# A change to a kernel

A Trainium2 kernel in raw Bass. Each change is traced through the code before it is run; then its result is given, and at the end why.

## The inputs

From the reference program:

~~~python
kernel_name = 'mk_macaron_d2_jaxref_r8_5c5668'
~~~

The reference program's inputs, by name, type and shape:

~~~text
L0_attn_x: float32 [4, 512, 128]
L0_attn_W_q: float32 [1024, 128]
L0_attn_W_k: float32 [1024, 128]
L0_attn_W_v: float32 [1024, 128]
L0_attn_W_o: float32 [128, 1024]
L0_ffn_Wg: float32 [128, 8]
L0_ffn_bg: float32 [8]
L0_ffn_W1: float32 [8, 128, 512]
L0_ffn_b1: float32 [8, 512]
L0_ffn_W2: float32 [8, 512, 128]
L0_ffn_b2: float32 [8, 128]
L1_attn_W_Q: float32 [128, 128]
L1_attn_W_K: float32 [128, 128]
L1_attn_W_V: float32 [128, 128]
L1_attn_W_K_prime: float32 [128, 128]
L1_attn_W_O: float32 [128, 128]
L1_attn_alpha: float32 []
L1_ffn_Wqkv: float32 [6, 128, 3072]
L1_ffn_q_scale: float32 [6, 64]
L1_ffn_k_scale: float32 [6, 64]
L1_ffn_Wo: float32 [6, 1024, 128]
L1_ffn_ln_g: float32 [6, 128]
L1_ffn_ln_b: float32 [6, 128]
L1_ffn_W1: float32 [6, 128, 682]
L1_ffn_b1: float32 [6, 682]
L1_ffn_W2: float32 [6, 341, 128]
L1_ffn_b2: float32 [6, 128]
~~~

## The kernel

This version passes the check below. Parts that the changes do not touch are left out, as marked.

~~~python
from contextlib import ExitStack
import numpy as np
import concourse.bass as bass
from concourse import mybir
ALU = mybir.AluOpType
ACT = mybir.ActivationFunctionType
AX_X = mybir.AxisListType.X
F32 = mybir.dt.float32
BF16 = mybir.dt.bfloat16
P = 128
D = 128
SEQS, T = 4, 512
TILES = T // P
# ... lines 14 to 18 left out
DEPTH, HEADS, DH, WINDOW = 6, 16, 64, 32
INNER = HEADS * DH
# ... lines 21 to 62 left out
def layernorm_block(nc, M, src, dst, name, shifted=None):
    WIDE = 32
    with ExitStack() as ctx:
# ... lines 66 to 75 left out
        def _(pe):
# ... lines 77 to 85 left out
            for s in range(SEQS):
                for i in range(TILES):
                    c = s * TILES + i
                    mm = pe.matmul(RSTD[s][:, i * P:(i + 1) * P], rstd[:, c:c + 1].broadcast_to([P, P]),
# ... lines 90 to 119 left out
def expert_block(nc, M, W, name, layers):
# ... lines 121 to 125 left out
    with ExitStack() as ctx:
# ... lines 127 to 163 left out
        def _(sp):
# ... lines 165 to 169 left out
            def load_spread(e, s):
                sp.dma_start(spread[:, e % 2, seq(s)], gates[e:e + 1, seq(s)].broadcast_to([P, T])) \
# ... lines 172 to 192 left out
        def _(pe):
            def first(i):
# ... lines 195 to 217 left out
            for i in range(LAG):
                first(i)
# ... lines 220 to 222 left out
            for i in range(LAG, UNITS):
                first(i)
# ... lines 225 to 428 left out
def local_transformer_block(nc, M, W, name):
    TS = SEQS * TILES
    CREDIT = 4
    KEPT = 3
    with ExitStack() as ctx:
# ... lines 434 to 455 left out
        wq_loaded, wk_loaded, wv_loaded, wo_loaded, w1_loaded, w2_loaded, scales_loaded = (
            sem(n) for n in ("wq_loaded", "wk_loaded", "wv_loaded", "wo_loaded", "w1_loaded", "w2_loaded", "scales_loaded"))
        gate_bias_loaded, lin_bias_loaded, norm_loaded = (
            sem(n) for n in ("gate_bias_loaded", "lin_bias_loaded", "norm_loaded"))
        tables_ready, cleared, x_added = (
            sem(n) for n in ("tables_ready", "cleared", "x_added"))
# ... lines 462 to 471 left out
        scales = sb("scales", [P, 4, DH])
        rot = sb("rot", [P, 4, TILES, DH])
# ... lines 474 to 477 left out
        qk_q, qk_k = (sb(n, [P, PAIRS, 2, DH]) for n in ("qk_q", "qk_k"))
# ... lines 479 to 493 left out
        heads = lambda a: a.rearrange("p (h d) -> p h d", d=DH)
        by_pair = lambda a: a.rearrange("p (c q d) -> p c q d", c=2, d=DH)
        pair_major = lambda a: a.rearrange("p q c d -> p c q d")
        spread_heads = lambda a, n: a.rearrange("p (c q o) -> p c q o", c=2, o=1).broadcast_to([P, 2, PAIRS, n])
        def upto(L, t, m=1):
            return L * (TS * m) + (t + 1 + CREDIT) * m
        def upto_seq(L, s, m=1):
# ... lines 501 to 507 left out
        def _(sp):
            def load_scales(L):
                sp.dma_start(scales[:, :, :],
                             W["scales"][ds(L, 1), :].broadcast_to([P, 4 * DH]).rearrange("p (a d) -> p a d", d=DH)
                             ).then_inc(scales_loaded, 16)
# ... lines 513 to 521 left out
            def load_values(L, t):
                i, b = t % TILES, (L * TS + t) % KEPT
# ... lines 524 to 554 left out
            def step(L, n, live, later):
# ... lines 556 to 558 left out
                if n == 1 and live(n):
                    sp.wait_ge(tables_ready, L * 4 + 4)
# ... lines 561 to 570 left out
            for n in range(TS):
                step(0, n, lambda t: t >= 0, False)
            for L in range(1, DEPTH):
                for n in range(TS):
                    step(L, n, lambda t: True, True)
            sp.wait_ge(wk_loaded, DEPTH * 16)
            sp.wait_ge(wq_loaded, DEPTH * 16)
            sp.wait_ge(wv_loaded, DEPTH * 16)
            sp.wait_ge(scales_loaded, (DEPTH + 1) * 16)
        @block.tensor
        def _(pe):
# ... lines 582 to 636 left out
            def scores(L, t):
                i = t % TILES
                pe.wait_ge(qT_ready, upto(L, t))
                for c in range(2):
                    pe.matmul(M.bank[YB + c], M.ident16[:, :],
                              M.mask[:, int(i > 0), :].rearrange("p (o k) -> p o k", o=1).broadcast_to([P, PAIRS, 2 * WINDOW]),
# ... lines 643 to 659 left out
            def values(L, t, follows):
                i, b = t % TILES, (L * TS + t) % KEPT
# ... lines 662 to 706 left out
            def spread(L, t):
# ... lines 708 to 710 left out
                for i in range(TILES):
                    mm = pe.matmul(M.bank[FB][:, i * P:(i + 1) * P], rstd[:, i:i + 1].broadcast_to([P, P]), M.ident[:, :],
# ... lines 713 to 785 left out
            for n in range(TS):
                step(0, n, lambda t: t >= 0)
            for L in range(1, DEPTH):
                for n in range(TS):
                    step(L, n, lambda t: True)
            for n in range(9):
                step(DEPTH, n, lambda t: t < 0)
        @block.scalar
        def _(act):
# ... lines 795 to 810 left out
            def copy_v(L, t):
                act.wait_ge(v_full, upto(L, t))
                before = t - 2 if t >= 2 else t - 2 + TS
                if L or t >= 2:
                    act.wait_ge(v2_loaded[before % TILES], v2_count(L if t >= 2 else L - 1, before))
                act.activation(V[:, (L * TS + t) % KEPT, :, :].rearrange("p c n -> p (c n)"), Y_, ACT.Copy).then_inc(v_ready, 1)
# ... lines 817 to 849 left out
            def step(L, n, live):
# ... lines 851 to 863 left out
                    gelu(L, n - 7, 1)
                if live(n - 8) and lasts(n - 8):
                    gelu(L, n - 8, 2)
                if live(n):
                    copy_v(L, n)
                    square_q(L, n)
                if live(n - 6) and lasts(n - 6):
                    affine(L, n - 6)
                if live(n - 1):
                    copy_k(L, n - 1)
                    copy_q(L, n - 1)
                if n % TILES == 1 and L < DEPTH:
                    after, s = divmod(n // TILES + 1, SEQS)
                    if L + after < DEPTH:
                        round_tokens(L + after, s)
            round_tokens(0, 0)
            for n in range(TS):
                step(0, n, lambda t: t >= 0)
            for L in range(1, DEPTH):
                for n in range(TS):
                    step(L, n, lambda t: True)
            for n in range(9):
                step(DEPTH, n, lambda t: t < 0)
        @block.gpsimd
        def _(pool):
            for one in (tq_full, tk_full, q_full, k_full, v_full, y_full, s_full, pt_full, pv_full, q_ready, k_ready,
                        mean_full, var_full, spread_full, ffn_full, rstd_ready):
                pool.sem_inc(one, CREDIT)
            pool.sem_inc(gate_full, CREDIT * FBLK)
            pool.sem_inc(lin_full, CREDIT * FBLK)
            def load_parts(L, k, loaded):
                slot = 3 if k == 1 and L % 2 else k
                pool.dma_start(w_hl[:, slot, :, :], M.parted[L, :, k, :, :]).then_inc(loaded, 16)
            load_parts(0, 1, wk_loaded)
            load_parts(0, 2, wv_loaded)
            load_parts(0, 0, wq_loaded)
            pool.memset(kT[:, :, 0:WINDOW], 0.0).then_inc(cleared, 1)
            pool.memset(V2[:, :, 0, :], 0.0).then_inc(cleared, 1)
            pool.memset(minus_half[:, :], -0.5).then_inc(cleared, 1)
            pool.wait_ge(cleared, 3)
            def root(L, t):
                step = L * (TS * 9) + t * 9
                pool.wait_ge(guess_ready, upto(L, t))
                pool.tensor_tensor(rt[:, :], rn[:, :], rn[:, :], ALU.mult).then_inc(root_step, 1)
                pool.wait_ge(root_step, step + 1)
                pool.tensor_tensor(rt[:, :], rt[:, :], ssq[:, :], ALU.mult).then_inc(root_step, 1)
                pool.wait_ge(root_step, step + 2)
                pool.sem_inc(pool_passed, 1)
                pool.tensor_scalar(ru[:, :], rt[:, :], 0.375, -1.25, ALU.mult, ALU.add).then_inc(root_step, 1)
                pool.wait_ge(root_step, step + 3)
                pool.tensor_tensor(ru[:, :], ru[:, :], rt[:, :], ALU.mult).then_inc(root_step, 1)
                pool.wait_ge(root_step, step + 4)
                pool.sem_inc(pool_passed, 1)
                pool.tensor_scalar(ru[:, :], ru[:, :], 1.875, None, ALU.add).then_inc(root_step, 1)
                pool.wait_ge(root_step, step + 5)
                pool.tensor_tensor(rn[:, :], rn[:, :], ru[:, :], ALU.mult).then_inc(root_step, 1)
                pool.wait_ge(root_step, step + 6)
                pool.tensor_tensor(rt[:, :], rn[:, :], rn[:, :], ALU.mult).then_inc(root_step, 1)
                pool.wait_ge(root_step, step + 7)
                pool.tensor_tensor(rt[:, :], rt[:, :], ssq[:, :], ALU.mult).then_inc(root_step, 1)
                pool.wait_ge(root_step, step + 8)
                pool.sem_inc(pool_passed, 1)
                pool.tensor_scalar(rt[:, :], rt[:, :], -0.5, 1.5, ALU.mult, ALU.add).then_inc(root_step, 1)
                pool.wait_ge(root_step, step + 9)
                pool.tensor_tensor(rn[:, :], rn[:, :], rt[:, :], ALU.mult).then_inc(root_ready, 1)
            def total_of(L, t, rotated, rc, rs, added):
                pool.wait_ge(rotated, upto(L, t))
                pool.tensor_tensor(rc, rc, rs[:, :], ALU.add).then_inc(added, 1)
            def scaled(L, t, added, turned, rc, a, out, ready):
                pool.wait_ge(root_ready, L * TS + (t + 1))
                pool.wait_ge(added, L * TS + (t + 1))
                pool.wait_ge(turned, upto(L, t - 1))
                pool.tensor_tensor(pair_major(out[:, :, :, :]), by_pair(rc), spread_heads(rn[:, a:a + HEADS], DH),
                                   ALU.mult).then_inc(ready, 1)
            def rest_of_tokens(L, s):
                pool.wait_ge(z_cut, L * SEQS + s + 1)
                if L * SEQS + s >= 2:
                    pool.wait_ge(q_full, upto(L, (s - 1) * TILES - 1))
                pool.tensor_tensor(z_lo[:, s % 2, :], zs[:, s, 0:T], z_bits[:, :], ALU.subtract).then_inc(z_split, 1)
            def normalise(L, t):
# ... lines 944 to 949 stand in the diff
                pool.wait_ge(var_ready, upto_seq(L, s))
                pool.tensor_tensor(rstd[:, :], var[:, :], minus_half[:, 0:TILES], ALU.pow).then_inc(rstd_step, 1)
                pool.wait_ge(rstd_step, step + 1)
                pool.tensor_tensor(vt[:, :], rstd[:, :], rstd[:, :], ALU.mult).then_inc(rstd_step, 1)
                pool.wait_ge(rstd_step, step + 2)
                pool.tensor_tensor(vt[:, :], vt[:, :], var[:, :], ALU.mult).then_inc(rstd_step, 1)
                pool.wait_ge(rstd_step, step + 3)
                pool.sem_inc(pool_passed, 1)
                pool.tensor_scalar(vt[:, :], vt[:, :], -0.5, 1.5, ALU.mult, ALU.add).then_inc(rstd_step, 1)
                pool.wait_ge(rstd_step, step + 4)
                pool.tensor_tensor(rstd[:, :], rstd[:, :], vt[:, :], ALU.mult).then_inc(rstd_ready, 1)
            def step(L, n, live):
                if n == 0 and 0 < L < DEPTH:
                    pool.wait_ge(q_full, upto(L, -1))
                    load_parts(L, 0, wq_loaded)
                if live(n - 1):
                    root(L, n - 1)
                if n == TS // 2 and L + 1 < DEPTH:
                    pool.wait_ge(k_full, upto(L, -1))
                    load_parts(L + 1, 1, wk_loaded)
                if live(n - 1):
# ... lines 971 to 976 stand in the diff
                if live(n - 2):
# ... lines 978 to 983 stand in the diff
                        rest_of_tokens(L + after, s)
                if live(n - 5) and lasts(n - 5):
                    deviation(L, n - 5)
            rest_of_tokens(0, 0)
            for n in range(TS):
                step(0, n, lambda t: t >= 0)
            for L in range(1, DEPTH):
                for n in range(TS):
                    step(L, n, lambda t: True)
            for n in range(5):
                step(DEPTH, n, lambda t: t < 0)
        @block.vector
        def _(dve):
            for one in (q_rotated, z_attn, max_ready, e_ready, k_rotated, p_summed, recip_ready, p_ready, q_totalled, k_totalled,
# ... lines 998 to 1010 stand in the diff
                    dve.wait_ge(z_high, L * SEQS + s)
                    dve.wait_ge(z_split, L * SEQS + s)
                dve.tensor_scalar(z_bits[:, :].bitcast(I32), zs[:, s, 0:T].bitcast(I32), LOW_BITS, None,
                                  ALU.bitwise_and).then_inc(z_cut, 1)
            def by_cosine(L, t, c, squared, bank, rc, ready, before):
                dve.wait_ge(squared, upto(L, t))
                dve.wait_ge(ready, upto(L, t - before))
                dve.tensor_tensor(heads(rc), heads(bank),
                                  rot[:, c, t % TILES, :].rearrange("p (o d) -> p o d", o=1).broadcast_to([P, HEADS, DH]),
                                  ALU.mult)
            def total_squares(L, t, a, totalled):
                dve.tensor_reduce(ssq[:, a:a + HEADS], heads(sq[:, :]), AX_X, ALU.add).then_inc(totalled, 1)
            def floored(L, t):
                dve.wait_ge(k_totalled, upto(L, t))
                dve.wait_ge(q_totalled, upto(L, t))
                dve.tensor_scalar(ssq[:, :], ssq[:, :], 1e-24, None, ALU.max).then_inc(floor_ready, 1)
            def guess(L, t):
                dve.wait_ge(floor_ready, upto(L, t))
                dve.tensor_scalar(rn[:, :].bitcast(I32), ssq[:, :].bitcast(I32), -0.5, float(0x5F3759DF), ALU.mult,
                                  ALU.add).then_inc(guess_ready, 1)
            def by_sine(L, t, c, bank, rs, rotated):
                dve.tensor_tensor(
                    rs[:, :].rearrange("p (h a d) -> p h a d", a=2, d=DH // 2),
                    bank.rearrange("p (h a d) -> p h a d", a=2, d=DH // 2)[:, :, ::-1, :],
                    rot[:, c, t % TILES, :].rearrange("p (o a d) -> p o a d", o=1, a=2).broadcast_to([P, HEADS, 2, DH // 2]),
                    ALU.mult).then_inc(rotated, 1)
            def maximum(L, t):
                dve.wait_ge(s_full, upto(L, t))
                dve.tensor_reduce(negmax[:, :], Y_.rearrange("p (h k) -> p h k", k=2 * WINDOW), AX_X, ALU.max,
                                  negate=True).then_inc(max_ready, 1)
            def subtract(L, t):
                dve.wait_ge(max_ready, upto(L, t))
                dve.tensor_tensor(pair_major(prob[:, :, :, :]), by_pair(Y_), spread_heads(negmax[:, :], 2 * WINDOW),
                                  ALU.add).then_inc(e_ready, 1)
            def sum_probs(L, t):
                dve.wait_ge(exp_done, upto(L, t))
                dve.tensor_reduce(total[:, :].rearrange("p (c q) -> p c q", c=2), pair_major(prob[:, :, :, :]), AX_X,
                                  ALU.add).then_inc(p_summed, 1)
            def invert(L, t):
                dve.wait_ge(p_summed, upto(L, t))
                dve.reciprocal(recip[:, :], total[:, :]).then_inc(recip_ready, 1)
            def add_attention(L, t):
                s, i = t // TILES % SEQS, t % TILES
                dve.wait_ge(y_full, upto(L, t))
                dve.tensor_tensor(zs[0:64, s, i * P:(i + 1) * P], zs[0:64, s, i * P:(i + 1) * P],
                                  M.bank[ZB][0:64, 0:P], ALU.add)
                dve.tensor_tensor(zs[64:P, s, i * P + 1:(i + 1) * P + 1], zs[64:P, s, i * P + 1:(i + 1) * P + 1],
                                  M.bank[ZB][64:P, 0:P], ALU.add).then_inc(z_attn, 1)
            def centre(L, t):
                s = t // TILES
                dve.wait_ge(mean_full, upto_seq(L, s))
                dve.tensor_tensor(xc[:, :], zs[:, s % SEQS, 0:T], M.bank[ZB], ALU.subtract).then_inc(centred, 1)
            def take_variance(L, t):
                dve.wait_ge(var_full, upto_seq(L, t // TILES))
                dve.tensor_scalar(var[:, :], M.bank[ZB].rearrange("p (i n) -> p i n", n=P)[:, :, 0], LN_EPS, None, ALU.add).then_inc(var_ready, 1)
            def rescale(L, t):
                dve.wait_ge(spread_full, upto_seq(L, t // TILES))
                dve.tensor_tensor(xn[:, :], xc[:, :], M.bank[FB], ALU.mult).then_inc(xn_scaled, 1)
            def hidden(L, t, k):
                if k == 0 and t == TILES - 1:
                    dve.wait_ge(lin_bias_loaded, L * 16 + 16)
                dve.wait_ge(lin_full, upto_seq(L, t // TILES, FBLK) - (FBLK - 1 - k))
                bank = FB if k == 2 else ZB
                dve.scalar_tensor_tensor(out=gg[0:blk(k), k, :], in0=M.bank[bank][0:blk(k), :], scalar=vec[0:blk(k), k:k + 1],
                                         in1=gg[0:blk(k), k, :], op0=ALU.add, op1=ALU.mult).then_inc(hid_ready, 1)
            def add_ffn(L, t):
                s = t // TILES
                r = s % SEQS
                dve.wait_ge(ffn_full, upto_seq(L, s))
                dve.scalar_tensor_tensor(out=zs[0:64, r, 0:T], in0=M.bank[ZB][0:64, :],
                                         scalar=vec[0:64, FBLK:FBLK + 1], in1=zs[0:64, r, 0:T],
                                         op0=ALU.add, op1=ALU.add)
                dve.scalar_tensor_tensor(out=zs[64:P, r, 1:T + 1], in0=M.bank[ZB][64:P, :],
                                         scalar=vec[64:P, FBLK:FBLK + 1], in1=zs[64:P, r, 1:T + 1],
# ... lines 1085 to 1092 stand in the diff
                    total_squares(L, n, HEADS, k_totalled)
                    if n or L:
                        dve.wait_ge(k_added, L * TS + n)
                    by_sine(L, n, 3, X_, rs_k, k_rotated)
                if live(n - 9) and lasts(n - 9):
                    hidden(L, n - 9, 2)
                if live(n - 4):
                    add_attention(L, n - 4)
                if live(n - 6) and lasts(n - 6):
                    rescale(L, n - 6)
                if live(n - 2):
                    sum_probs(L, n - 2)
                    invert(L, n - 2)
                if live(n - 5) and lasts(n - 5):
                    take_variance(L, n - 5)
# ... lines 1108 to 1113 stand in the diff
                    hidden(L, n - 7, 0)
                if live(n - 4) and lasts(n - 4):
                    centre(L, n - 4)
                if live(n):
                    floored(L, n)
                    guess(L, n)
                if live(n - 9) and lasts(n - 9):
                    add_ffn(L, n - 9)
                if live(n):
                    by_sine(L, n, 1, W_, rs_q, q_rotated)
                if live(n - 1):
                    maximum(L, n - 1)
                    subtract(L, n - 1)
                if n % TILES == 0 and L < DEPTH:
                    after, s = divmod(n // TILES + 1, SEQS)
                    if L + after < DEPTH:
                        cut_tokens(L + after, s)
            cut_tokens(0, 0)
            for n in range(TS):
                step(0, n, lambda t: t >= 0)
            for L in range(1, DEPTH):
                for n in range(TS):
                    step(L, n, lambda t: True)
            for n in range(9):
                step(DEPTH, n, lambda t: t < 0)
            dve.wait_ge(z_ffn, upto_seq(DEPTH, -1))
            x_out = M.x[:, :].rearrange("p (s n) -> p s n", n=T)
            dve.scalar_tensor_tensor(out=x_out[0:64], in0=zs[0:64, :, 0:T], scalar=0.5, in1=x_out[0:64],
                                     op0=ALU.mult, op1=ALU.add)
            dve.scalar_tensor_tensor(out=x_out[64:P], in0=zs[64:P, :, 1:T + 1], scalar=0.5, in1=x_out[64:P],
                                     op0=ALU.mult, op1=ALU.add).then_inc(x_added, 1)
def full_attention_block(nc, M, W):
    GROUPS = 4 * SEQS
    SLOTS = 16
    CUT, TURN, LATER, VALUES, SUMS, BACK, OUT = 16, 18, 20, 23, 39, 43, 46
    PROJECT = -14
    FIRST, LAST = PROJECT - 2, SLOTS * GROUPS + OUT - SLOTS + 1
    SETS, KEPT = 4, 4
    HI, SELECTED, SIGNS, SUM_ROW = 3 * AD, 0, 2, 4
    with ExitStack() as ctx:
        sem = stage_semaphores(nc, ctx, "full")
        sb = lambda n, s, d=F32: ctx.enter_context(nc.sbuf_tensor(f"full_{n}", s, d))
        a_full, a_free, b_full, b_free = (sem(n) for n in ("a_full", "a_free", "b_full", "b_free"))
        values_done, values_out, mixed_ready, prepared = (
            sem(n) for n in ("values_done", "values_out", "mixed_ready", "prepared"))
        folded, parted, split_ready, low_cut, low_ready, widened, cut = (
            sem(n) for n in ("folded", "parted", "split_ready", "low_cut", "low_ready", "widened", "cut"))
        coefs = sb("coefs", [P, 2])
        other = sb("other", [P, 1])
        qkk_loaded, v_loaded, out_loaded = (sem(n) for n in ("qkk_loaded", "v_loaded", "out_loaded"))
        wqkk = sb("wqkk", [P, 3, 4 * P])
        wv_full, wo_full = sb("wv", [P, D]), sb("wo", [P, 4 * D])
        plain = sb("plain", [P, 2, T])
        high = sb("high", [P, 2, T])
        rest = sb("rest", [P, 2, T])
        qkk = sb("qkk", [P, KEPT, 3, T], F32R)
        shifted = sb("shifted", [P, 2, T], F32R)
        least = sb("least", [P, 2, TILES, 4, 2])
        lowest = sb("lowest", [P, 2, TILES, P])
        recip = sb("recip", [P, 2, TILES, 4])
        wide = sb("wide", [P, 2, TILES, P])
        V = sb("V", [P, 2, TILES, AH, 32])
        probT = sb("probT", [P, SETS, 4, T])
        raw = sb("raw", [P, 2, T])
        part = sb("part", [P, 2, T])
        mixed = sb("mixed", [P, T])
        block = ctx.enter_context(nc.Block())
        B = M.bank
        A_PAIRS, B_BANKS, PV = ((0, 1), (2, 3)), (4, 5, 6), 7
        def at(K, offset):
            u, k = divmod(K - offset, SLOTS)
            return (u, k) if 0 <= u < GROUPS else (None, None)
        def begins(K, offset):
            u, k = at(K, offset)
            return u if k == 0 else None
        def value_step(K):
            u, k = at(K, VALUES)
            return (u, k // 8, k % 8 // 2) if u is not None and k % 2 == 0 else (None, None, None)
        a_nth, b_nth = {}, {}
        for K in range(FIRST, LAST + 1):
# ... lines 1194 to 1351 left out
        def _(pool):
            pool.memset(lowest[:, :, :, :], 0.0).then_inc(prepared, 1)
            for K in range(FIRST, LAST + 1):
# ... lines 1355 to 1367 left out
                if u is not None:
                    pool.wait_ge(a_free, a_nth["sums", u] + 1)
                    pool.tensor_copy(wide[:, :, :, :].rearrange("p y i (r e) -> p (y i r) e", e=32),
                                     recip[:, :, :, :].rearrange("p y i (r o) -> p (y i r) o", o=1).broadcast_to([P, 8 * TILES, 32])) \
# ... lines 1372 to 1377 left out
        def _(dve):
# ... lines 1379 to 1385 left out
            dve.tensor_tensor(coefs[:, :], coefs[:, :], other[:, :].broadcast_to([P, 2]), ALU.mult).then_inc(folded, 1)
            dve.wait_ge(folded, 2)
            dve.tensor_tensor(coefs[:, :], coefs[:, :], M.sel[:, SUM_ROW:SUM_ROW + 1].broadcast_to([P, 2]), ALU.add).then_inc(prepared, 1)
# ... lines 1389 to 1448 left out
def program(nc, A, out):
    M = Shared()
    with ExitStack() as ctx:
        sb = lambda n, s, d=F32: ctx.enter_context(nc.sbuf_tensor(n, s, d))
        sem = lambda n: ctx.enter_context(nc.semaphore(n))
        M.psum = ctx.enter_context(nc.psum_tensor("psum", [P, 8, 512], F32))
        M.bank = [M.psum[:, b, :] for b in range(8)]
        M.x = sb("x", [P, NTOK])
        M.zs = sb("zs", [P, SEQS, T + 2])
        M.ident = sb("ident", [P, P])
        M.ident16 = sb("ident16", [P, P], BF16)
        M.mean_w = sb("mean_w", [P, P])
        M.tables = sb("tables", [P, 4, TILES, DH])
        mask32 = sb("mask32", [P, 2, 2 * WINDOW])
        M.mask = sb("mask", [P, 2, 2 * WINDOW], BF16)
        M.sel = sb("sel", [P, 5])
        M.alpha = sb("alpha", [P, 1])
        M.parted = nc.dram_tensor("parted", (DEPTH, P, 3, 2, INNER), F32).ap()
        x_loaded, const_loaded, consts = sem("x_loaded"), sem("const_loaded"), sem("consts")
        M.moe_loaded, M.lin_loaded, M.full_loaded, stored = (
            sem("moe_loaded"), sem("lin_loaded"), sem("full_loaded"), sem("stored"))
        early = ctx.enter_context(ExitStack())
        M.xh = early.enter_context(nc.sbuf_tensor("xh_early", [P, NTOK], F32))
        with ExitStack() as moe:
# ... lines 1473 to 1482 left out
            with nc.Block() as block:
                @block.sync
                def _(sp):
# ... lines 1486 to 1489 left out
                    sp.dma_start(M.tables[:, :, :, :], A["tables"].rearrange("p (a i d) -> p a i d", a=4, d=DH)).then_inc(const_loaded, 16)
# ... lines 1491 to 1495 left out
                    sp.dma_start(M.alpha[:, :], A["alpha"].broadcast_to([P, 1])).then_inc(M.full_loaded, 16)
# ... lines 1497 to 1504 left out
            expert_block(nc, M, A, "moe0", range(DEPTH // 2))
# ... lines 1506 to 1508 left out
            expert_block(nc, M, A, "moe1", range(DEPTH // 2, DEPTH))
# ... lines 1510 to 1525 left out
def rotary_constants():
    f = np.float32
    half = np.arange(0, DH, 2).astype(f)
    inv_freq = f(1.0) / np.power(f(10000.0), half / f(DH)).astype(f)
    t = np.arange(T).astype(f)
    freqs = (t[:, None] * inv_freq[None, :]).astype(f)
    base = (half + f(0.4 * DH)) / f(1.4 * DH)
# ... lines 1533 to 1540 left out
    return np.ascontiguousarray(tab.reshape(4, TILES, P, DH).transpose(2, 0, 1, 3).reshape(P, -1))
# ... lines 1542 to 1552 left out
def layout(I):
    c = np.ascontiguousarray
    I = {k: np.asarray(v) for k, v in I.items()}
    pairs = lambda w: c(w.reshape(LIN_HEADS // 2, P, D).transpose(1, 0, 2).reshape(P, -1))
    L1 = "L1_ffn_"
    b1, vecs = I[L1 + "b1"], np.zeros((DEPTH, P, 2 * FBLK + 3), np.float32)
    w2 = np.zeros((DEPTH, P, FBLK, D), np.float32)
# ... lines 1560 to 1567 left out
    swap = lambda a: np.concatenate([a[:, DH // 2:], a[:, :DH // 2]], 1)
# ... lines 1569 to 1574 left out
    return {
        "xT": c(I["L0_attn_x"].reshape(NTOK, D).T),
        "ident": np.eye(P, dtype=np.float32), "mask": mask_constant(), "tables": rotary_constants(),
# ... lines 1578 to 1586 left out
        "wqkv": I[L1 + "Wqkv"],
               "w1": I[L1 + "W1"], "w2": c(w2.reshape(DEPTH, P, -1)), "vec": vecs,
        "wo": c(I[L1 + "Wo"].reshape(DEPTH, 2, PAIRS // 2, 2, DH, D).transpose(0, 3, 4, 1, 2, 5).reshape(DEPTH, P, -1)),
        "scales": np.concatenate([np.concatenate([qs, swap(qs), ks, swap(ks)], 1), np.zeros((1, 4 * DH), np.float32)]),
# ... lines 1591 to 1602 left out
~~~

## The check

Each version is built for the chip and then run in the instruction-level simulator with its race detector on. The run must end, and the outputs must be finite and agree with the reference within bounds. A version can fail by a data race, a semaphore race, a deadlock, NaN or inf, wrong values, a read of memory that it has not written, or a refusal by the build. The simulator fills memory that was never written with NaN and refuses most reads of bytes that still belong to an earlier tile.

## Change 1, to the kernel above

~~~diff
--- before.py
+++ after.py
@@ -944,6 +944,13 @@
                 pool.wait_ge(recip_ready, upto(L, t))
                 both = pair_major(prob[:, :, :, :])
                 pool.tensor_tensor(both, both, spread_heads(recip[:, :], 2 * WINDOW), ALU.mult).then_inc(p_ready, 1)
+            def factors(L, first):
+                if first == 2:
+                    pool.wait_ge(scales_loaded, L * 16 + 16)
+                for a in range(first, first + 2):
+                    pool.tensor_tensor(rot[:, a, :, :], M.tables[:, a, :, :],
+                                       scales[:, a, :].rearrange("p (o d) -> p o d", o=1).broadcast_to([P, TILES, DH]),
+                                       ALU.mult).then_inc(tables_ready, 1)
             def deviation(L, t):
                 s = t // TILES
                 step = L * (SEQS * 4) + s * 4
@@ -971,6 +978,8 @@
                     scaled(L, n - 1, k_added, tk_full, rc_k[:, (n - 1) % 2, :], HEADS, qk_k, k_ready)
                     total_of(L, n - 1, q_rotated, rc_q[:, :], rs_q, q_added)
                     scaled(L, n - 1, q_added, tq_full, rc_q[:, :], 0, qk_q, q_ready)
+                if n == 0 and 0 < L < DEPTH:
+                    factors(L, 0)
                 if n == TS - 1 and L + 1 < DEPTH:
                     pool.wait_ge(v_full, upto(L, n))
                     load_parts(L + 1, 2, wv_loaded)
@@ -978,6 +987,8 @@
                     normalise(L, n - 2)
                 if live(n):
                     total_of(L, n, k_rotated, rc_k[:, n % 2, :], rs_k, k_added)
+                if n == TS - 1 and L + 1 < DEPTH:
+                    factors(L + 1, 2)
                 if n % TILES == 2 and L < DEPTH:
                     after, s = divmod(n // TILES + 1, SEQS)
                     if L + after < DEPTH:
@@ -998,13 +1009,12 @@
                         floor_ready, guess_ready, centred, var_ready, xn_scaled, z_ffn):
                 dve.sem_inc(one, CREDIT)
             dve.sem_inc(hid_ready, CREDIT * FBLK)
-            def factors(L):
-                dve.wait_ge(scales_loaded, L * 16 + 16)
-                for a in range(4):
+            def factors():
+                dve.wait_ge(scales_loaded, 16)
+                for a in (2, 3, 0, 1):
                     dve.tensor_tensor(rot[:, a, :, :], M.tables[:, a, :, :],
                                       scales[:, a, :].rearrange("p (o d) -> p o d", o=1).broadcast_to([P, TILES, DH]),
                                       ALU.mult).then_inc(tables_ready, 1)
-                dve.wait_ge(tables_ready, L * 4 + 4)
             def cut_tokens(L, s):
                 dve.wait_ge(z_ffn, upto_seq(L, s - SEQS))
                 if L + s:
@@ -1085,8 +1095,10 @@
                                          op0=ALU.add, op1=ALU.add).then_inc(z_ffn, 1)
             def step(L, n, live):
                 if live(n):
+                    if n == 0 and L == 0:
+                        factors()
                     if n == 0:
-                        factors(L)
+                        dve.wait_ge(tables_ready, L * 4 + 2)
                     by_cosine(L, n, 2, k_squared, X_, rc_k[:, n % 2, :], k_ready, 2)
                     if n or L:
                         dve.wait_ge(root_ready, L * TS + n)
@@ -1108,6 +1120,8 @@
                 if live(n - 8) and lasts(n - 8):
                     hidden(L, n - 8, 1)
                 if live(n):
+                    if n == 0:
+                        dve.wait_ge(tables_ready, L * 4 + 4)
                     by_cosine(L, n, 0, q_squared, W_, rc_q[:, :], q_ready, 1)
                     total_squares(L, n, 0, q_totalled)
                 if live(n - 7) and lasts(n - 7):
~~~

### Trace

1. The hunks, in diff order.
 - Hunk 1: Pool gains `factors(L, first)`, writing `rot[:, first:first+2]` from `M.tables` and `scales`, two `tables_ready` increments a call; only `first == 2` waits on `scales_loaded`.
 - Hunk 2: Pool `step` calls `factors(L, 0)` at n = 0, 0 < L < DEPTH, after `scaled(... qk_q ...)`.
 - Hunk 3: Pool `step` calls `factors(L + 1, 2)` at n = TS-1 = 15, L+1 < DEPTH, after `total_of(L, n, k_rotated, ...)`.
 - Hunk 4: Vector `factors()` now serves layer 0 only, in order (2, 3, 0, 1); its closing wait is gone.
 - Hunk 5: Vector at n = 0 waits `tables_ready >= L*4+2` before the cosine product for k.
 - Hunk 6: Vector at n = 0 waits `tables_ready >= L*4+4` before the cosine product for q.

2. Counts on `tables_ready`. Layer 0: Vector gives 1, 2 (rows 2, 3) and 3, 4 (rows 0, 1). Layer 1: Pool step (0, 15) gives 5, 6 and step (1, 0) gives 7, 8. Layer 3: step (2, 15) gives 13, 14 and (3, 0) gives 15, 16. Layer 5: 21, 22, then 23, 24. Vector waits 2 and 4, 6 and 8, 14 and 16, 22 and 24. Each lower value names rows 2, 3 and each upper value rows 0, 1, matching `by_cosine(L, n, 2...)`, `by_sine(L, n, 3...)`, then indices 0 and 1. At L = DEPTH both Pool conditions are false, and `live(0)` is false on Vector. No increment is missing.

3. Does layer 0 lose protection with the removed wait? Vector's own read after write needs a semaphore, as the Trainium skill's VectorE page says of consecutive Vector operations. The removed wait was `L * 4 + 4` at the end of the old function. Rows 2, 3 are now covered by `wait_ge(tables_ready, 2)` and rows 0, 1 by the wait for 4 ahead of index 0. `by_sine(L, n, 1...)` stands later still. Covered.

4. Can Pool overwrite rows 2, 3 while Vector still reads them for layer L, t = 15? Just before, `total_of` executes `pool.wait_ge(rotated, upto(L, t))`: for L = 0, t = 15 that is 0 + 16 + 4 = 20. `k_rotated` starts at CREDIT = 4, so 20 needs sixteen real increments, the last by `by_sine(0, 15, 3...)`. That read is finished. The row 2 read, `by_cosine(0, 15, 2...)`, carries no increment, but sits earlier on the same Vector queue, which the skill calls strict FIFO; the product it wrote is consumed by this same `total_of`. In addition, `root_ready`/`k_added` waits and a reduction stand around it. For L = 4 the value is 64 + 20 = 84, the same position. Ordered.

5. The same question for rows 0, 1 at Pool step (L, 0). `live(-1)` is true for L >= 1, so `total_of(L, -1, q_rotated, ...)` ran first, waiting `upto(L, -1)` = L*16 + 4, for L = 1: 20. That is the increment of `by_sine(0, 15, 1...)`, the last reader of row 1, with row 0's reader ahead of it on Vector. `factors(L, 0)` follows in program order on Pool, whose waits block it. Write after read closes here; Vector's layer-0 writes to the rows precede the same waits, so write after write closes too.

6. Are `scales` right when Pool reads them? `factors(1, 2)` waits 32, the second load. The load follows `sp.wait_ge(tables_ready, L * 4 + 4)` in the Sync step n = 1; the line issuing it is left out, but the tail `scales_loaded, (DEPTH + 1) * 16` and the extra zero row in `"scales"` fit one initial load plus one per layer. `factors(1, 0)` has no wait of its own, yet runs later on Pool than the wait for 32. Could load 2 overwrite `scales` before it? Sync waits tables_ready 8, which comes only when all four Pool products of layer 1 have completed. For layer 5, load 6 waits 24. No overlap.

7. Does any wait meet foreign increments? Pool's first increment (5) needs `scales_loaded` 32, hence Sync's wait for 4 to have passed, and `k_rotated` 20, hence both Vector waits of layer 0. Vector's and Pool's increments never mix. Between 5, 6 and 7, 8 all come from Pool; a late Vector wait for 6 seeing 7 or 8 still implies 5 and 6. Clean.

8. Deadlock: Vector step (L, 0) opens by waiting for Pool's step (L-1, 15). Pool there needs `guess_ready` and `q_rotated` for t = 14, `recip_ready` for 13, `k_rotated` for 15, all Vector work of step (L-1, 15) or earlier, plus `tk_full` and `tq_full` for 13 and `v_full` for 15 from TensorE, and `scales_loaded` from a Sync load. None comes from Vector step (L, 0). The `k_added` wait of the same Vector step already demanded Pool's `total_of` of t = 15.

9. The second wait, L*4+4, needs Pool step (L, 0): `q_full` for t = 15, which the Vector q product of t = 15 implies through `q_squared`; `guess_ready` for 15; `tk_full` and `tq_full` for t = 14; `q_rotated` for 15. `maximum(L-1, 14)` in Vector step (L-1, 15) waits `s_full` for t = 14, whose scores wait `qT_ready`, so those transposes are done by then. Sync's step (L, 1) therefore waits on nothing that its own later loads must feed, as far as the printed lines reach; the bodies of its load steps are left out. No cycle appears.

10. Operands and first writers. The Pool product has three SBUF operands, fp32, the same views Vector used; no PSUM appears. `M.tables` is loaded in an earlier block, and Pool's access follows Vector's waits on its own use of them. The skill's warning on Pool reading another core's partitions does not bite: the products are elementwise, each partition from itself. `rot` has no other reader in the printed lines. No new memory.

11. Weighing: every removed order has a replacement. The riskiest access is Pool's write of `rot[:, 2:4]` for the next layer during step 15, closed by `pool.wait_ge(rotated, upto(L, t))` in `total_of`. The residual doubt is in the left-out Sync and TensorE lines. The forecast is a pass.

Verdict before the run: it passes the check (chance of passing: 90 in 100).

### Result

The version passed the check. It also gave the right result on a Trainium2 chip.

## Why change 1 passed

A near version failed with a data race:

~~~text
RaceCondition: Single-core race (core 0)
READ(loc0_rot) without proper synchronization with prior op WRITE(loc0_rot) which is DVE instruction #417, but this READ is only synchronized with DVE instructions through #416.
Prior Instruction I-31564 : DVE TensorTensor out=[dt.float32@loc0_rot_set+512:[[1024, 128], [1, 256]]] in=[dt.float32@tables_set+512:[[1024, 128], [1, 256]], dt.float32@loc0_scales_set+128:[[256, 128], [0, 4], [1, 64]]] op=AluOpType.mult  update:S[loc0_tables_ready]++1
[cut]
~~~

From that version to this one:

~~~diff
--- before.py
+++ after.py
@@ -1012,5 +1012,5 @@
             def factors():
                 dve.wait_ge(scales_loaded, 16)
-                for a in range(4):
+                for a in (2, 3, 0, 1):
                     dve.tensor_tensor(rot[:, a, :, :], M.tables[:, a, :, :],
                                       scales[:, a, :].rearrange("p (o d) -> p o d", o=1).broadcast_to([P, TILES, DH]),
~~~

The place that breaks most easily is layer 0 on Vector. `factors()` no longer ends with a wait for all four rows, so the order in which it builds them must match two partial waits. `for a in (2, 3, 0, 1)` makes `tables_ready` reach 2 once rows 2 and 3 are written, which is what `dve.wait_ge(tables_ready, L * 4 + 2)` assumes before `by_cosine(L, n, 2, ...)` and the later `by_sine(L, n, 3, ...)`. The wait for `L * 4 + 4` then covers rows 0 and 1.

The near version had `range(4)`, so a count of 2 meant rows 0 and 1. Its message names a write at `loc0_rot_set+512`. A row holds TILES × DH = 256 elements, so 512 is row 2, the third write (#417); the reader was synchronized only through #416, row 1. The reading instruction is cut from the message; it is likely `by_cosine(0, 0, 2, ...)`.

The code's counts and the race detector's message decide the case: in this check a read after a write on the Vector engine needs a wait that covers the write, or an explicit drain, and, as the Trainium skill's VectorE page says, the DRAIN after each operation does not make such a read safe. In the kernel before the change, the closing wait for `L * 4 + 4` made any row order safe.

The trace in hindsight. The forecast was right. Step 2 decided it by pairing counts 1, 2 with rows 2, 3 and counts 3, 4 with rows 0, 1. Step 3 then saw that the removed wait is replaced row by row, and why the same engine still needs it. Step 6 rested on the left-out line that issues the next `scales` load, and step 9 on the left-out bodies of the Sync load steps, and both said so; step 11 added the left-out TensorE lines. The check's pass settles those doubts for the simulator, and the chip's right result shows that its run ended correctly.

To carry over. When one wait for all parts of a table is split into partial waits on a counter, check that the order of the writes makes each count stand for the very rows read after it, also on one Vector queue.
